# Layer-2 row splitting for the final aggregation: packed bf16 parts with the casts shared between the Scalar and Vector engines

A Trainium2 kernel in raw Bass, reviewed for correctness before it was run.

## The reference

~~~python
import numpy as np
import jax
import jax.numpy as jnp
def _softmax(x, axis=-1):
    return jax.nn.softmax(x, axis=axis)
def _gelu(x):
    return jax.nn.gelu(x, approximate=True)
def _silu(x):
    return jax.nn.silu(x)
def _sigmoid(x):
    return jax.nn.sigmoid(x)
def _layernorm(x, axis=-1, eps=1e-05):
    m = jnp.mean(x, axis=axis, keepdims=True)
    v = jnp.var(x, axis=axis, keepdims=True)
    return (x - m) / jnp.sqrt(v + eps)
def _scatter_add(tgt, idx, src, axis=0):
    return tgt.at[idx].add(src)
def _segment_sum(src, seg, n):
    return jax.ops.segment_sum(src, seg, n)
kernel_name = 'mk_gnn_preln_d2_gnn_r8_53c5c5'
def setup_inputs(seed: int=0):
    np.random.seed(seed)
    _w = jnp.asarray
    def _rec_inputs():
        import jax
        import jax.numpy as jnp
        _gk = jax.random.key(seed)
        x = -0.000202 + 1 * jax.random.normal(jax.random.fold_in(_gk, 1), (12500, 64), jnp.float32)
        _s = jax.random.randint(jax.random.fold_in(_gk, 2), (200000,), 0, 12500, jnp.int32)
        _d = jax.random.randint(jax.random.fold_in(_gk, 3), (200000,), 0, 12500, jnp.int32)
        _loop = jnp.arange(12500, dtype=jnp.int32)
        src = jnp.concatenate([_s, _d, _loop])
        dst = jnp.concatenate([_d, _s, _loop])
        _o = jnp.argsort(dst, stable=True)
        src = src[_o]
        dst = dst[_o]
        edge_type_65 = jax.random.randint(jax.random.fold_in(_gk, 13), (412500,), 0, 65, jnp.int32)
        return (x, src, dst, edge_type_65)
    x, src, dst, edge_type_65 = _rec_inputs()
    def _L0_gnn_setup():
        import jax, jax.numpy as jnp
        import numpy as np
        N_SRC = 12500
        N_DST = 12500
        N_EDGES = 200000
        D = 64
        key = jax.random.key(seed)
        k1, k2, k3 = jax.random.split(key, 3)
        src_emb = jax.random.normal(k1, (N_SRC, D), dtype=jnp.float32)
        edge_src = jax.random.randint(k2, (N_EDGES,), 0, N_SRC, dtype=jnp.int64)
        edge_dst = jax.random.randint(k3, (N_EDGES,), 0, N_DST, dtype=jnp.int64)
        return {'src_emb': src_emb, 'edge_src': edge_src, 'edge_dst': edge_dst, 'n_dst': N_DST}
    _L0_gnn_all = _L0_gnn_setup()
    _L0_gnn_in = {k: v for k, v in _L0_gnn_all.items() if k in ()}
    del _L0_gnn_all
    def _L1_gnn_setup():
        import jax, jax.numpy as jnp
        import numpy as np
        N, E, D, R, L = (6250, 75000, 64, 65, 2)
        def _rgcn_conv(x, src, dst, edge_type, W_r, W_root, b):
            n, d = x.shape
            r = W_r.shape[0]
            seg = dst * r + edge_type
            msg = x[src]
            agg = jax.ops.segment_sum(msg, seg, num_segments=n * r).reshape(n, r, d)
            cnt = jax.ops.segment_sum(jnp.ones((msg.shape[0],), x.dtype), seg, num_segments=n * r).reshape(n, r, 1)
            mean = agg / jnp.maximum(cnt, 1.0)
            out = jnp.einsum('nrd,rdk->nk', mean, W_r)
            return out + x @ W_root + b
        key = jax.random.key(seed)
        ks = jax.random.split(key, 10)
        x = jax.random.normal(ks[0], (N, D), dtype=jnp.float32)
        edge_index = jax.random.randint(ks[1], (2, E), 0, N, dtype=jnp.int64)
        edge_type = jax.random.randint(ks[2], (E,), 0, R, dtype=jnp.int64)
        s = 1.0 / np.sqrt(D)
        W = jax.random.normal(ks[3], (L, R, D, D), dtype=jnp.float32) * s
        root = jax.random.normal(ks[4], (L, D, D), dtype=jnp.float32) * s
        bias = jax.random.normal(ks[5], (L, D), dtype=jnp.float32) * 0.01
        res_W = jax.random.normal(ks[6], (L, D, D), dtype=jnp.float32) * s
        res_b = jax.random.normal(ks[7], (L, D), dtype=jnp.float32) * 0.01
        return {'x': x, 'edge_index': edge_index, 'edge_type': edge_type, 'W': W, 'root': root, 'bias': bias, 'res_W': res_W, 'res_b': res_b}
    _L1_gnn_all = _L1_gnn_setup()
    _L1_gnn_in = {k: v for k, v in _L1_gnn_all.items() if k in ('W', 'root', 'bias', 'res_W', 'res_b')}
    del _L1_gnn_all
    return {'x': x, 'src': src, 'dst': dst, 'edge_type_65': edge_type_65, 'L1_gnn_W': _L1_gnn_in['W'], 'L1_gnn_root': _L1_gnn_in['root'], 'L1_gnn_bias': _L1_gnn_in['bias'], 'L1_gnn_res_W': _L1_gnn_in['res_W'], 'L1_gnn_res_b': _L1_gnn_in['res_b']}
def reference(x, src, dst, edge_type_65, L1_gnn_W, L1_gnn_root, L1_gnn_bias, L1_gnn_res_W, L1_gnn_res_b):
    import jax
    import jax.numpy as jnp
    def _L0_gnn_ref(src_emb, edge_src, edge_dst, n_dst):
        import jax, jax.numpy as jnp
        import numpy as np
        N_SRC = 12500
        N_DST = 12500
        N_EDGES = 200000
        D = 64
        n_src = src_emb.shape[0]
        ones = jnp.ones(edge_src.shape[0], dtype=src_emb.dtype)
        out_deg = jax.ops.segment_sum(ones, edge_src, num_segments=n_src)
        in_deg = jax.ops.segment_sum(ones, edge_dst, num_segments=n_dst)
        src_norm = jnp.clip(out_deg, 1.0) ** (-0.5)
        dst_norm = jnp.clip(in_deg, 1.0) ** (-0.5)
        h_src = src_emb * src_norm[:, None]
        msgs = h_src[edge_src]
        agg = jax.ops.segment_sum(msgs, edge_dst, num_segments=n_dst)
        return agg * dst_norm[:, None]
    def _L1_gnn_ref(x, edge_index, edge_type, W, root, bias, res_W, res_b):
        import jax, jax.numpy as jnp
        import numpy as np
        N, E, D, R, L = (6250, 75000, 64, 65, 2)
        def _rgcn_conv(x, src, dst, edge_type, W_r, W_root, b):
            n, d = x.shape
            r = W_r.shape[0]
            seg = dst * r + edge_type
            msg = x[src]
            agg = jax.ops.segment_sum(msg, seg, num_segments=n * r).reshape(n, r, d)
            cnt = jax.ops.segment_sum(jnp.ones((msg.shape[0],), x.dtype), seg, num_segments=n * r).reshape(n, r, 1)
            mean = agg / jnp.maximum(cnt, 1.0)
            out = jnp.einsum('nrd,rdk->nk', mean, W_r)
            return out + x @ W_root + b
        src, dst = (edge_index[0], edge_index[1])
        h = x
        for l in range(W.shape[0]):
            conv = _rgcn_conv(h, src, dst, edge_type, W[l], root[l], bias[l])
            conv = jax.nn.relu(conv)
            res = jax.nn.relu(h @ res_W[l] + res_b[l])
            h = conv + res
        return h
    edge_index = jnp.stack([src, dst])
    h = jnp.maximum(_layernorm(x, axis=-1), 0.0)
    x = x + _L0_gnn_ref(h, src, dst, 12500)
    h = jnp.maximum(_layernorm(x, axis=-1), 0.0)
    x = x + _L1_gnn_ref(h, edge_index, edge_type_65, L1_gnn_W, L1_gnn_root, L1_gnn_bias, L1_gnn_res_W, L1_gnn_res_b)
    return x
_drawn_inputs = setup_inputs
def setup_inputs(seed=0):
    import zlib
    import numpy as np
    out = dict(_drawn_inputs(seed))
    spreads = {}
    factors = {'L1_gnn_bias': 8.0, 'L1_gnn_res_b': 23.448}
    for name, (base, spread) in spreads.items():
        noise = np.random.default_rng([zlib.crc32(name.encode()), seed]).standard_normal(out[name].shape)
        drawn = base * np.exp(spread * noise) if base else spread * noise
        out[name] = jnp.asarray(drawn.astype(out[name].dtype))
    for name, factor in factors.items():
        out[name] = (out[name] * factor).astype(out[name].dtype)
    return out
~~~

## The kernel before

This version passed the check below.

Parts that the change does not touch are left out, as marked.

~~~python
import concourse.bass as bass
from concourse import mybir
from collections import namedtuple
from contextlib import ExitStack
P = 128
W = P // 2
Turn = namedtuple("Turn", "s m n u v y s_half n_half h_half loads gathers then")
class Chain:
    def __init__(self, eng, sem):
        self.eng, self.sem, self.n, self.base = eng, sem, 0, 0
    def __call__(self, ins, wait_alone=None):
        self.n += 1
        ins.then_inc(self.sem, 1)
        if wait_alone:
            wait_alone(self.eng, self.sem, self.base + self.n)
        else:
            self.eng.wait_ge(self.sem, self.base + self.n)
    def enter(self, i, per):
        self.before, self.per = self.n, per
        self.base, self.n = i * per + self.before, 0
    def leave(self, rounds):
        assert self.n == self.per, (self.n, self.per)
# ... lines 23 to 27 left out
def gnn_kernel(nc, N, E, R, D, x, src, dst, etype, rel_W, root, bias, res_W, res_b,
               tile_base, iota_row, part_col, ident_in, step_diff, out):
    f32, bf16, i32 = mybir.dt.float32, mybir.dt.bfloat16, mybir.dt.int32
    ALU, ACT, AX = mybir.AluOpType, mybir.ActivationFunctionType, mybir.AxisListType
    NB = -(-N // P)
    S = NB
    LEFT = left_of(N)
    OFF = P + LEFT
    TAILS = (S,) if LEFT + N % P == P else (S, S + 1)
    NBK = TAILS[-1] + 1
    T = -(-E // (P * S))
    J = 3
    ROOM = (J, 2 * J, 2 * J)
    K = T // J
    SIGNS = 4
    ET = S * T
    FULL = E // P
    REST = E - FULL * P
    CH = -(-(ET + 2 * T) // P)
    ETP = CH * P
    RUN = P + 1
    RX = R + 2
    YW = RX * D
    BANK = 512
    YC = -(-YW // BANK)
    SG = 3
    YG = -(-YC // SG)
    EPS = 1e-5
    KR = K + 2
    KS = K - 3
    BODY = (1, 0, 1, 1, 1, 1, 0, 1, 1, 1)
    BG, BH = sum(BODY), len(BODY)
    BODIES = (NBK - 5) // (BG + BH)
    LEAVE = NBK - 3 - BODIES * (BG + BH)
    LAST = LEAVE // 2 - (1 - LEAVE // 2 % 2)
    Q = 1 + BODIES * BG + LAST
    NH = NBK - 1 - Q
    ALONE = NH - 1 - BODIES * BH - LAST
    ND = P // 2
    CC = 8
    CHUNKS = ND // CC
    FILLS = 2 * CHUNKS
    FC = CC // 2
    NEAR = 4
    NE = NBK + NBK % 2
    BY_DVE = ((1, 1),)
    DVE_EVICTS = len(BY_DVE) * CHUNKS
    ACT_EVICTS = 2 * FILLS - DVE_EVICTS
    GB = 4
    GROUPS = -(-NH // GB)
    FAR_SRC = 1 << 14
    assert T == J * K and S % 2 == 0 and NBK * P * RX < 1 << 24
    assert FC * NBK <= BANK and N + OFF < FAR_SRC and Q % 2 == 0 and ALONE in range(4)
    HP_WORDS = NBK * 3 * D // 2
    XTRA = max(2 * GB * P, HP_WORDS + Q * T - 3 * ETP)
    HP0 = 3 * ETP + XTRA - HP_WORDS
    CELLS = (FULL + (1 if REST else 0) + 1) * P
    ctx = ExitStack()
    with ctx:
        def sb(name, shape, dt):
            return ctx.enter_context(nc.sbuf_tensor(name, shape, dt))
        def pb(name):
            return ctx.enter_context(nc.psum_tensor(name, [P, BANK], f32))
        def sem(name):
            return ctx.enter_context(nc.semaphore(name))
        h0_table = nc.dram_tensor("h0_table", [NBK * P, D], f32, kind="Internal").ap()
        y_table = [nc.dram_tensor(f"y_table{l}", [NBK * P * RX, D], f32, kind="Internal").ap()
                   for l in range(2)]
        key_row = nc.dram_tensor("key_row", [1 + ETP, P], f32, kind="Internal").ap()
        dump = nc.dram_tensor("dump", [P, 2, 16], f32, kind="Internal").ap()
# ... lines 98 to 171 left out
        QB = -(-NBK // 4)
        block_parts = [(b, min(b + QB, NBK)) for b in range(0, NBK, QB)]
        PARTS = len(block_parts)
# ... lines 175 to 186 left out
        def t_buf(n):
            t_at[0] += n
            assert t_at[0] <= 3 * YW // 2
            return w_scr[:, t_at[0] - n:t_at[0]]
        head_g, head_b = t_buf(CH).bitcast(i32), t_buf(CH).bitcast(i32)
        head_lo = t_buf(CH).bitcast(bf16).rearrange("p (c b) -> p c b", b=2)
# ... lines 193 to 203 left out
        h_cols = edges[:, HP0:HP0 + HP_WORDS].bitcast(bf16).rearrange("p (h c) -> p h c", c=3 * D)
        counts = scr[:, 0:NBK * P // 2].bitcast(bf16)
        LO_WORDS, HI_WORDS = CC * P // 2, CC * NE // 2
        far_at = (CHUNKS - NEAR) * LO_WORDS
# ... lines 208 to 215 left out
        def counts_at(half, f):
            at = half * ND + f * FC
            return counts[:, at * NBK:(at + FC) * NBK]
        small = flat(same_more).bitcast(f32)
        slots_in = small[:, 0:4 * D].bitcast(i32).rearrange("p (v a d) -> p v a d", v=2, a=2)
        slot_miss, slot_src = small[:, 4 * D:5 * D], small[:, 5 * D:6 * D]
        slot_i, slot_lo, slot_hi = (small[:, k * D:(k + 1) * D].bitcast(i32) for k in (6, 7, 8))
        node_lo = flat(rr)[:, 0:2 * D].bitcast(bf16).rearrange("p (v c b) -> p v c b", v=2, b=2)
        node_hi = flat(rr)[:, 2 * D:4 * D].bitcast(bf16).rearrange("p (v c b) -> p v c b", v=2, b=2)
        RC, OC = J * K * (D + 1), J * K * W
        odd_home = (w_raw[:, :], w_scr, w_scr)
        assert RC + OC <= YW
        def rows_of(l, u):
            if u == 0 or ROOM[l] == J:
                return rows
            return odd_home[l][:, 0:RC].rearrange("p (j k d) -> p j k d", j=J, k=K)
        def onehot_of(l, u):
            if u == 0 or ROOM[l] == J:
                return onehot
            return odd_home[l][:, RC:RC + OC].rearrange("p (j k n) -> p j k n", j=J, k=K)
        parts_b = [scr[:, v * K * 4 * D:(v + 1) * K * 4 * D].rearrange("p (k a d) -> p k a d", k=K, a=4)
                   for v in range(2)]
        def upper_half(ap):
            return ap.bitcast(bf16).rearrange("p k (d b) -> p k d b", b=2)[:, :, :, 1]
        onehot_b = flat(onehot).bitcast(bf16).rearrange("p (u j k n) -> p u j k n", u=2, j=J, k=K)
        def idx_of(l, u, j):
            return idx_st[:, u * J + j, :]
        g_at = [0]
        def g_buf(n):
            g_at[0] += n
            return flat(onehot)[:, g_at[0] - n:g_at[0]]
        g_eq, g_dup, g_below, g_target_b = (g_buf(P) for _ in range(4))
        g_rows, g_old, g_new, g_block = (g_buf(D + 1) for _ in range(4))
        g_target, g_rank, g_cnt = (g_buf(1) for _ in range(3))
        g_edge, g_idx = g_buf(3).bitcast(i32), g_buf(3).bitcast(i32)
        TILES = FULL + (1 if REST else 0)
        BEYOND = 1 << 23
        FAR = 1 << 22
        sums_table = [None] + [nc.dram_tensor(f"sums_table{l}", [NBK * P, D + 1], f32, kind="Internal").ap()
                               for l in range(3)]
        cells_of = {name: nc.dram_tensor(f"{name}_cells", [CELLS], i32, kind="Internal").ap()
                    for name in ("src", "dst")}
        slot_table = nc.dram_tensor("slot_table", [GROUPS * GB * P, 2 * D], i32, kind="Internal").ap()
        col_table = nc.dram_tensor("col_table", [2, P, ETP], i32, kind="Internal").ap()
        pair_table = nc.dram_tensor("pair_table", [NB * P * R, 1], f32, kind="Internal").ap()
        sums_ps = [pb(f"sums_ps{i}") for i in range(2)]
        y_ps = [pb(f"y_ps{i}") for i in range(2)]
        t_ps = ctx.enter_context(nc.psum_tensor("t_ps", [P, 2 * BANK], bf16))
# ... lines 264 to 318 left out
        sq_read = sem("sq_read")
        sq_ready = sem("sq_ready")
        part_ready, rest_ready = sq_ready, sq_read
        rows_centred = sem("rows_centred")
        xc_ready = sem("xc_ready")
        sq_in = sem("sq_in")
        sq_out = sem("sq_out")
        h0_ready = sem("h0_ready")
        h0_saved = sem("h0_saved")
        w_loaded = [sem(f"w_loaded{l}") for l in range(2)]
        b_loaded = [sem(f"b_loaded{l}") for l in range(2)]
        w_ready = [sem(f"w_ready{l}") for l in range(2)]
        passed = sem("passed")
        out_saved = sem("out_saved")
        rows_split = sem("rows_split")
        gathered = [[[sem(f"gathered{l}{u}{j}") for j in range(J)] for u in range(2)] for l in range(3)]
        idx_staged = [sem(f"idx_staged{l}") for l in range(3)]
        onehot_ready = [sem(f"onehot_ready{l}") for l in range(3)]
        agg_done = [sem(f"agg_done{l}") for l in range(3)]
        sums_read = [sem(f"sums_read{l}") for l in range(3)]
        block_done = [sem(f"block_done{l}") for l in range(3)]
        block_read = [sem(f"block_read{l}") for l in range(3)]
        h_ready = [sem(f"h_ready{l}") for l in range(3)]
        hT_done = [sem(f"hT_done{l}") for l in range(2)]
        hT_ready = [sem(f"hT_ready{l}") for l in range(2)]
        y_done = [sem(f"y_done{l}") for l in range(2)]
        y_read = [sem(f"y_read{l}") for l in range(2)]
        y_saved = [[sem(f"y_saved{l}{k}") for k in range(2)] for l in range(2)]
        slots_saved = [sem(f"slots_saved{v}") for v in range(2)]
        rr_loaded = [None] + [[sem(f"rr_loaded{l}{k}") for k in range(2)] for l in (1, 2)]
        key_loaded = [sem(f"key_loaded{j}") for j in range(J)]
        key_used = sem("key_used")
        block = ctx.enter_context(nc.Block())
        N_CONST = 5
        LACK = [max(0, min(K, (S - 1) * T + (j + 1) * K - TILES)) for j in range(J)]
        HEAD = P - OFF % P
        XF = (N - HEAD) // P
        XR = N - HEAD - XF * P
        EVAC = 4
        TG = -(-CH // EVAC)
        assert XF + 2 + (XR > 0) == NBK and YG == 3
        def y_cols(c):
            return min(BANK, YW - c * BANK)
        def group_cols(g):
            return min(SG * BANK, YW - g * SG * BANK)
        Y_AFTER = ((), (0, 1), range(2, YG))
        def turns_from(i, s, m, kinds, then):
            out = []
            for k, gathers in enumerate(kinds):
# ... lines 368 to 372 left out
                s, m = s + gathers, m + 1
            return out
        def body_turns(i):
            return turns_from(i, 1, 1, BODY, BODY[0])
        FIRST = turns_from(0, 0, 0, (1,), BODY[0] if BODIES else 1)[0]
        LEAVING = turns_from(0, 1 + BODIES * BG, 1 + BODIES * BH, (1,) + (0,) * ALONE + (1,) * (LAST - 1), 0)
        def spread_root_at(n):
            return 2 * n + 2
        def wait_alone(eng, sem, value):
            eng.wait_ge(sem, value)
# ... lines 383 to 612 left out
        def _(pool):
# ... lines 614 to 641 left out
            def gather_heads(g):
                for k in range(members(g)):
                    b = Q + 1 + g * GB + k
                    pool.indirect_dma_start(
                        out=rows_at[:, g % 2, k, :], out_offset=None,
                        in_=cells_of["dst"].rearrange("(r c) -> r c", c=P),
                        in_offset=bass.IndirectOffsetOnAxis(ap=tau[:, b:b + 1], axis=0)).then_inc(row_landed[g % 2], 16)
            def find_starts(g):
                n = members(g)
# ... lines 651 to 696 left out
            with pool.If(in_windows == 1):
                for l in range(3):
# ... lines 699 to 705 left out
                    def gather_group(s, u, j, tiles):
                        q = s * J + j
                        wait_alone(pool, idx_staged[l], q + 1)
                        wait_alone(pool, rows_split if l == 2 else agg_done[l], q + 1)
                        for k in range(tiles):
                            pool.indirect_dma_start(
                                out=rows_of(l, u)[:, j, k, 0:D], out_offset=None, in_=table,
                                in_offset=bass.IndirectOffsetOnAxis(ap=idx_of(l, u, j)[:, k:k + 1], axis=0))\
                                .then_inc(gathered[l][u][j], 16)
                    with pool.Fori(0, S // 2 - 1 if l else Q // 2) as i:
                        for u in range(2):
# ... lines 717 to 759 left out
        def _(act):
# ... lines 761 to 773 left out
            act.wait_ge(heads_summed, 1)
            nc.scalar.activation(head_cnt, sums_ps[0][:, 0:NBK], ACT.Copy).then_inc(heads_copied, 1)
            act.wait_ge(heads_summed, 2)
            nc.scalar.activation(head_sum[0:NBK, :], sums_ps[1][0:NBK, 0:P], ACT.Copy).then_inc(heads_copied, 1)
            act.wait_ge(heads_summed, 3)
            nc.scalar.activation(tau, sums_ps[0][:, 0:NBK], ACT.Copy).then_inc(tau_ready, 1)
            nc.scalar.activation(tau_base, sums_ps[0][:, 0:NBK], ACT.Copy, scale=float(P)).then_inc(tau_ready, 1)
            for n, (b0, b1) in enumerate(block_parts):
                act.wait_ge(xc_ready, n + 1)
# ... lines 783 to 798 left out
            def stage(l, s, u, j):
                q0 = s * T + j * K
                idx = pair_i if l else src_i
                of = idx[:, q0:q0 + K] if isinstance(s, int) else idx[:, bass.ds(q0, K)]
                nc.scalar.activation(idx_of(l, u, j), of, ACT.Copy).then_inc(idx_staged[l], 1)
            def read_sums(l, s, par):
                act.wait_ge(agg_done[l], s * J + ROOM[l])
                act.wait_ge(block_done[l], s + 1)
                held = P if l == 2 else D + 1
# ... lines 808 to 813 left out
            def emit_y(l, s, u, i, parts=range(YG), copied=False):
                for g in parts:
# ... lines 816 to 819 left out
                    for c in range(g * SG, min(g * SG + SG, YC)):
                        act.wait_ge(y_done[l], s * YC + c + 1)
                        o = (c - g * SG) * BANK
                        nc.scalar.activation(ystage[:, n % 2, o:o + y_cols(c)],
                                             y_ps[c % 2][:, 0:y_cols(c)], ACT.Copy).then_inc(y_read[l], 1)
            act.wait_ge(flag_ready, 1)
            in_windows = act.value_load(flag[0:1, 0:1], min_val=0, max_val=1)
            with act.If(in_windows == 1):
# ... lines 828 to 838 left out
                for j in range(J):
                    stage(0, 0, 0, j)
                nc.scalar.activation(tick[:, 0:1], eps[:, :], ACT.Copy).then_inc(sums_read[0], 1)
                nc.scalar.activation(col[:, 3:4], eps[:, :], ACT.Copy).then_inc(y_read[0], 1)
                turn(2, key_col)
                turn(3, pair_i)
                def cast_rows():
                    for a in range(3):
                        for n, (b0, b1) in enumerate(block_parts):
                            if a:
                                act.wait_ge(rest_ready, PARTS + (a - 1) * PARTS + n + 1)
                            elif HP0 + b1 * 3 * D // 2 > ETP + XTRA:
                                act.wait_ge(cols_saved, 32)
                            nc.scalar.activation(h_cols[:, b0:b1, a * D:(a + 1) * D], xc[:, b0:b1, :], ACT.Copy)\
                              .then_inc(part_ready, 1)
                def act_turn(now):
# ... lines 855 to 893 left out
                copy_hT(0, n, n % 2)
                emit_y(0, n, n % 2, n // 2, copied=True)
                for l in (1, 2):
                    ahead = ROOM[l] // J
                    act.wait_ge(agg_done[l], J)
                    for s in range(ahead):
                        for j in range(J):
                            stage(l, s, s, j)
                    nc.scalar.activation(tick[:, l:l + 1], eps[:, :], ACT.Copy).then_inc(sums_read[l], 1)
                    if l < 2:
                        nc.scalar.activation(col[:, 3:4], eps[:, :], ACT.Copy).then_inc(y_read[l], 1)
                    def act_step(i, u, last=False):
                        s = i * 2 + u
                        more = not isinstance(s, int) or s + ahead < S
                        def stage_ahead(j):
                            if more:
                                act.wait_ge(rows_split if l == 2 else agg_done[l], s * J + j + 1 + ROOM[l])
                                stage(l, s + ahead, (u + ahead) % 2, j)
                        read_sums(l, s, 1 - u)
                        stage_ahead(0)
                        stage_ahead(1)
                        if l < 2:
                            emit_y(l, s, u, i, Y_AFTER[1])
                        stage_ahead(2)
                        if last:
                            read_sums(l, S, 1)
                        if l < 2:
                            emit_y(l, s, u, i, Y_AFTER[2])
                        if last and l < 2:
                            for s in TAILS:
                                emit_y(l, s, s % 2, S // 2)
# ... lines 925 to 929 left out
            with act.Else():
                for l in range(2):
                    nc.scalar.activation(col[:, 3:4], eps[:, :], ACT.Copy).then_inc(y_read[l], 1)
                    def finish_act(s, u, i):
                        if l == 0:
# ... lines 935 to 943 left out
        def _(pe):
# ... lines 945 to 965 left out
            for c in range(CH):
                ins = nc.tensor.matmul(sums_ps[0][:, 0:NBK], head_oh_lo[:, c, :], head_oh_hi[:, c, 0:NBK],
                                       start=c == 0, stop=c == CH - 1)
            ins.then_inc(heads_summed, 1)
# ... lines 970 to 1038 left out
            with pe.If(in_windows == 1):
                clear_sums(1, D + 1, stop=True).then_inc(agg_done[0], ROOM[0])
                turn(2, "key", f_key)
                turn(3, "pair", f_pair)
# ... lines 1043 to 1045 left out
                def add_tiles(s, u, j, half, k0, k1):
                    if k0 == 0:
# ... lines 1048 to 1050 left out
                        pe.wait_ge(onehot_ready[0], s * J + j + 1)
                        pe.wait_ge(gathered[0][u][j], half * (16 * K) + 16 * K)
                    for k in range(k0, k1):
                        c = column_of(j * K + k, T, LEFT)
# ... lines 1055 to 1108 left out
                THIRDS = [(0, 4), (4, 8), (8, K)] if K > 8 else [(0, 1), (1, 2), (2, K)]
# ... lines 1110 to 1158 left out
                for l in (1, 2):
                    width = D
                    held = P if l == 2 else D + 1
                    clear_sums(1, held, stop=True).then_inc(agg_done[l], ROOM[l])
                    nc.tensor.transpose(t_ps[:, 0:P], ident_b[:, :], ident_b[:, :]).then_inc(block_done[l], 1)
                    if l < 2:
# ... lines 1165 to 1167 left out
                    def sum_step(i, u, last=False):
                        s = i * 2 + u
                        for j in range(J):
                            q = s * J + j
                            tiles = K - LACK[j] if last else K
                            if j == 0:
                                pe.wait_ge(sums_read[l], s + 1)
                                clear_sums(u, held)
                            ends = last and j == J - 1
                            if l < 2 and j and not ends:
                                transform(l, s, Y_AFTER[j - 1][1:])
                            pe.wait_ge(onehot_ready[l], q + 1)
                            if l == 2:
                                pe.wait_ge(rows_split, q + 1 + ROOM[l])
                            else:
                                pe.wait_ge(gathered[l][u][j], i * (16 * K) + 16 * tiles)
                            for k in range(tiles):
                                c = column_of(j * K + k, T, LEFT)
                                if l == 2:
                                    tile = parts_b[(u + j) % 2][:, k, :, :].rearrange("p a d -> p (a d)")\
                                        .bitcast(bf16).rearrange("p (d b) -> p d b", b=2)[:, :, 1]
                                    for a in (0, P):
                                        ins = nc.tensor.matmul(sums_ps[u][:, c:c + W], tile[:, a:a + P],
                                                               onehot_b[:, u, j, k, :], start=False, stop=False)
                                    continue
                                ins = nc.tensor.matmul(sums_ps[u][0:width, c:c + W], rows_of(l, u)[:, j, k, 0:width],
                                                       onehot_of(l, u)[:, j, k, :], start=False, stop=False)
                            if j == J - 1:
                                ins = clear_sums(u, held, start=False, stop=True)
                            ins.then_inc(agg_done[l], 1)
                            if j == 0:
                                turn_block(l, s, u)
                            if ends:
                                if l < 2:
                                    transform(l, s, Y_AFTER[j - 1][1:])
                                turn_block(l, S, 0)
                            if l < 2:
                                transform(l, s, Y_AFTER[j][0:1])
# ... lines 1206 to 1215 left out
            with pe.Else():
                for kind in range(4):
                    cols = D + 1 if kind else 1
                    def add_tile(t):
                        pe.wait_ge(g_idx_ready, kind * TILES + t + 1)
                        nc.tensor.transpose(sums_ps[0][:, 0:P], g_target_b, ident[:, :])\
                          .then_inc(g_turned, 1)
                        pe.wait_ge(g_eq_ready, kind * TILES + t + 1)
                        pe.wait_ge(g_rows_ready, kind * TILES + t + 1)
                        nc.tensor.matmul(sums_ps[1][:, 0:cols], g_eq, g_rows[:, D + 1 - cols:D + 1],
                                         start=True, stop=True).then_inc(g_summed, 1)
                    with pe.Fori(0, FULL) as t:
# ... lines 1228 to 1241 left out
        def _(dve):
            V = nc.vector
# ... lines 1244 to 1265 left out
            step(V.scalar_tensor_tensor(in_win, f_rel, 0.0, ordered, ALU.is_ge, ALU.mult))
            V.scalar_tensor_tensor(in_win, f_rel, W - 1.0, in_win, ALU.is_le, ALU.mult).then_inc(win_ready, 1)
            step(V.tensor_scalar(head_g, raw["next"].rearrange("p (c e) -> p c e", e=P)[:, :, P - 1], float(OFF), None,
                                 ALU.add))
# ... lines 1270 to 1286 left out
            dve.wait_ge(loaded["type"], 48)
            V.scalar_tensor_tensor(f_key, raw["dst"], float(R), raw["type"], ALU.mult, ALU.add).then_inc(f_ready["key"], 1)
            step(V.tensor_scalar(f_src, f_src, float(NBK * P - 1), float(RX), ALU.min, ALU.mult))
            dve.wait_ge(f_ready["key"], 1)
# ... lines 1291 to 1302 left out
            dve.wait_ge(sq_read, len(block_parts))
            V.tensor_scalar(nrm[:, 0, 0:NBK], nrm[:, 0, 0:NBK], 1.0 / D, None, ALU.mult).then_inc(sq_in, 1)
            dve.wait_ge(win_summed, 1)
            step(V.tensor_reduce(win_cnt[:, :], block_ps[0:1, 0:P], AX.X, ALU.add))
# ... lines 1307 to 1326 left out
            for b0, b1 in block_parts:
                V.scalar_tensor_tensor(xc[:, b0:b1, :], xc[:, b0:b1, :], 0.0,
                                       nrm[:, 3, b0:b1].unsqueeze(2).to_broadcast([P, b1 - b0, D]),
                                       ALU.max, ALU.mult).then_inc(h0_ready, 1)
            dve.wait_ge(over_summed, 1)
            step(V.tensor_reduce(col[0:1, 0:1], block_ps[0:1, 0:NH], AX.X, ALU.add))
# ... lines 1333 to 1370 left out
            def split_w(l):
                dve.wait_ge(w_loaded[l], 16 * 6)
                to = parts_of[l]
                step(V.tensor_copy(to[:, 0, :], w_raw[:, :]))
                step(V.tensor_tensor(w_raw[:, :], w_raw[:, :], to[:, 0, :], ALU.subtract))
                step(V.tensor_copy(to[:, 1, :], w_raw[:, :]))
                step(V.tensor_tensor(to[0:D, 2, :], w_raw[0:D, :], to[0:D, 1, :], ALU.subtract))
                V.tensor_copy(to[D:P, 2, :], to[D:P, 0, :]).then_inc(w_ready[l], 1)
                dve.wait_ge(w_ready[l], 1)
            def finish_block0(s):
# ... lines 1381 to 1386 left out
                step(V.reciprocal(col[:, 1:2], col[:, 1:2]))
                V.scalar_tensor_tensor(xs, ps[:, 0:D], col[:, 1:2], xs, ALU.mult, ALU.add)\
                 .then_inc(block_read[0], 1)
                wait_alone(dve, block_read[0], s + 2)
# ... lines 1391 to 1393 left out
                step(V.reciprocal(col[:, 2:3], col[:, 2:3]))
                step(V.tensor_scalar(h[:, :], xs, mv[:, 0:1], col[:, 2:3], ALU.subtract, ALU.mult))
                split_h(0, s)
            def finish_block(l, s, stored=False):
# ... lines 1398 to 1416 left out
            def split_step(i, u, last=False):
                s = i * 2 + u
                s_par[0] = u
                take_step(2, s, u)
                for j in range(J):
                    q = s * J + j
                    dve.wait_ge(agg_done[2], q + 1)
                    for k in range(K):
                        at = j * K + k
                        ins = V.tensor_scalar(onehot_b[:, u, j, k, :], iota[:, 0:W], step_rel[:, u, at:at + 1], None,
                                              ALU.is_equal)
                    ins.then_inc(onehot_ready[2], 1)
                    tiles = K - LACK[j] if last else K
                    dve.wait_ge(gathered[2][u][j], i * (16 * K) + 16 * tiles)
                    to = parts_b[(u + j) % 2]
                    dve.wait_ge(agg_done[2], q - 1 + ROOM[2])
                    step(V.tensor_tensor(
                        to[:, :, 0, :], rows_of(2, u)[:, j, :, 0:D],
                        step_val[:, u, j * K:(j + 1) * K].unsqueeze(2).to_broadcast([P, K, D]), ALU.mult))
                    step(V.tensor_tensor(to[:, :, 1, :], to[:, :, 0, :], upper_half(to[:, :, 0, :]), ALU.subtract))
                    V.tensor_tensor(to[:, :, 2, :], to[:, :, 1, :], upper_half(to[:, :, 1, :]), ALU.subtract)\
                     .then_inc(rows_split, 1)
                    if j == 1:
                        finish_block(2, s)
            def split_rows():
                dve.wait_ge(h0_saved, H0_SAVED)
                for a in range(2):
                    for n, (b0, b1) in enumerate(block_parts):
                        dve.wait_ge(part_ready, PARTS + a * PARTS + n + 1)
                        V.tensor_tensor(xc[:, b0:b1, :], xc[:, b0:b1, :], h_cols[:, b0:b1, a * D:(a + 1) * D],
                                        ALU.subtract).then_inc(rest_ready, 1)
            def x_of(at):
                return x_sb[:, at, :] if isinstance(at, int) else x_sb[:, bass.ds(at, 1), :].rearrange("p a d -> p (a d)")
            def ask_deg_root(deg_ap):
                V.tensor_scalar_max(col[:, 0:1], deg_ap, 1.0).then_inc(sq_in, 1)
            def add_to_x(at, root):
                xs = x_of(at)
                dve.wait_ge(sq_out, root)
                step(V.reciprocal(col[:, 1:2], col[:, 1:2]))
                step(V.scalar_tensor_tensor(xs, agg[:, :], col[:, 1:2], xs, ALU.mult, ALU.add), wait_alone)
                step(V.bn_stats(stats[:, :], xs), wait_alone)
                V.bn_aggr(mv[:, :], stats[:, :]).then_inc(sq_in, 1)
            def norm_x(n, at, root):
                dve.wait_ge(sq_out, root)
                step(V.reciprocal(col[:, 2:3], col[:, 2:3]))
                step(V.tensor_scalar(h[:, :], x_of(at), mv[:, 0:1], col[:, 2:3], ALU.subtract, ALU.mult))
                split_h(0, n)
            def take_gathered(s):
# ... lines 1465 to 1473 left out
            def match_slots(m, v, loads):
# ... lines 1475 to 1477 left out
                step(V.tensor_scalar(slot_miss, slots_in[:, v, 0, :], node_now[:, :], None, ALU.is_equal, ALU.add,
                                     accum_out=edge_cnt[:, v:v + 1]))
                step(V.tensor_scalar(slot_miss, slot_miss, -float(FAR_SRC), float(FAR_SRC + OFF), ALU.mult, ALU.add))
                V.tensor_tensor(slot_src, slot_miss, slots_in[:, v, 1, :], ALU.add).then_inc(slots_used, 1)
            def split_slots(m, v):
# ... lines 1483 to 1486 left out
                step(V.tensor_single_scalar(slot_hi, slot_i, 7, ALU.arith_shift_right))
                step(V.tensor_copy(node_lo[:, v, :, :], slot_lo.unsqueeze(2).to_broadcast([P, D, 2])))
                step(V.tensor_copy(node_hi[:, v, :, :], slot_hi.unsqueeze(2).to_broadcast([P, D, 2])))
            def chunk_onehots(m, v, k):
                if not isinstance(m, int) or m:
                    dve.wait_ge(hist_put, m * FILLS - FILLS + 2 * k + 2)
                for to, of, n in ((lo_oh, node_lo, ND), (hi_oh, node_hi, NE // 2)):
                    ins = V.tensor_tensor(
                        to[k].rearrange("p k (n b) -> p k n b", b=2),
                        iota[:, 0:2 * n].rearrange("p (n b) -> p n b", b=2).unsqueeze(1).to_broadcast([P, CC, n, 2]),
                        of[:, v, k * CC:(k + 1) * CC, :].unsqueeze(2).to_broadcast([P, CC, n, 2]), ALU.is_equal)
                ins.then_inc(hist_oh_ready, 1)
            def evict(m, k):
# ... lines 1500 to 1507 left out
            with dve.If(in_windows == 1):
# ... lines 1509 to 1569 left out
                if BODIES:
                    with dve.Fori(0, BODIES) as i:
                        step.enter(i, BG * 17 + (BH - BG) * 8 + BH * 7)
                        for now in body_turns(i):
                            dve_turn(now)
                        step.leave(BODIES)
                for now in LEAVING:
                    dve_turn(now)
                take_counted(NH - 1)
                add_to_x(NH + Q, spread_root_at(Q + NH) - 1)
                norm_x(Q + NH - 1, NH + Q, spread_root_at(Q + NH))
                take_gathered(Q)
                ask_deg_root(edge_cnt[:, 2:3])
                add_to_x(Q, spread_root_at(Q + NH) + 1)
                norm_x(Q + NH, Q, spread_root_at(Q + NH) + 2)
                split_w(1)
                dve.wait_ge(cols_back, 32)
                for l in (1, 2):
                    V.tensor_copy(col[:, 0:1], eps[:, :]).then_inc(h_ready[l], 1)
                    V.tensor_copy(tick[:, 3 + l:4 + l], eps[:, :]).then_inc(block_read[l], 1)
                    if l == 2:
                        V.tensor_copy(col[:, 1:2], eps[:, :]).then_inc(rows_split, ROOM[l])
                        dve.wait_ge(gathered[2][0][0], 16 * K)
                        for to in parts_b:
                            step(V.memset(to[:, :, 3, :], 0.0))
                        with dve.Fori(0, S // 2 - 1) as i:
                            s_half[0] = i
                            step.enter(i, 2 * (4 + 2 * J))
                            for u in range(2):
                                split_step(i, u)
                            step.leave(S // 2 - 1)
                        s_half[0] = None
                        for u in range(2):
                            split_step(S // 2 - 1, u, u == 1)
                        for s in TAILS:
                            finish_block(l, s)
                        continue
                    with dve.Fori(0, S // 2) as i:
                        s_half[0] = i
                        step.enter(i, 2 * (7 + 2 * J))
                        for u in range(2):
                            s = i * 2 + u
                            s_par[0] = u
# ... lines 1613 to 1626 left out
            with dve.Else():
                step.n, step.base = n_before, 0
                dve.wait_ge(h0_saved, H0_SAVED)
                V.memset(scr[:, :], 0.0).then_inc(zeros_ready, 1)
                dve.wait_ge(zeros_ready, 1)
                g_chain = Chain(dve, g_step)
# ... lines 1633 to 1636 left out
                for kind in range(4):
# ... lines 1638 to 1640 left out
                    def add_tile(t):
                        dve.wait_ge(edges_loaded[kind], (t + 1) * 48)
                        e_src, e_dst, e_type = (g_edge[:, a:a + 1] for a in range(3))
                        if kind == 0:
                            g_chain(V.scalar_tensor_tensor(g_target, e_dst, float(R), e_type, ALU.mult, ALU.add))
                        else:
                            g_chain(V.tensor_scalar(g_target, e_dst, float(OFF), None, ALU.add))
                        if kind == 1:
                            g_chain(V.tensor_scalar(g_idx[:, 1:2], e_src, float(OFF), None, ALU.add))
                        if kind >= 2:
                            g_chain(V.scalar_tensor_tensor(g_idx[:, 2:3], e_dst, float(R), e_type,
                                                           ALU.mult, ALU.add))
                            g_chain(V.tensor_scalar(g_rank, e_src, float(OFF), float(RX), ALU.add, ALU.mult))
                            g_chain(V.tensor_tensor(g_idx[:, 1:2], g_rank, e_type, ALU.add))
                        V.tensor_copy(g_target_b, g_target.to_broadcast([P, P])).then_inc(g_idx_ready, 1)
                        dve.wait_ge(g_turned, kind * TILES + t + 1)
                        g_chain(V.tensor_scalar(g_eq, sums_ps[0][:, 0:P], g_target, None, ALU.is_equal))
                        g_chain(V.tensor_tensor(g_dup, g_eq, g_below, ALU.mult))
                        g_chain(V.tensor_reduce(g_rank, g_dup, AX.X, ALU.add))
                        g_chain(V.tensor_scalar(g_rank, g_rank, 1.0, float(BEYOND), ALU.min, ALU.mult))
# ... lines 1661 to 1695 left out
_NAMES = ["x", "src", "dst", "edge_type_65", "L1_gnn_W", "L1_gnn_root", "L1_gnn_bias", "L1_gnn_res_W",
          "L1_gnn_res_b"]
def layout(N, E):
# ... lines 1699 to 1705 left out
    return {
        "tile_base": np.ascontiguousarray(base.reshape(ch, P).T.astype(np.float32)),
        "iota_row": np.tile(np.arange(2 * P, dtype=np.float32), (P, 1)),
# ... lines 1709 to 1712 left out
def kernel(**inputs):
# ... lines 1714 to 1719 left out
    N, D = inputs["x"].shape
    E = inputs["src"].shape[0]
    for name, a in [(n, inputs[n]) for n in _NAMES] + list(layout(N, E).items()):
        a = _np.ascontiguousarray(a)
        arrays[f"in_{name}"] = a
        args.append(nc.dram_tensor(f"in_{name}", a.shape, _mybir.dt.from_np(a.dtype), kind="ExternalInput").ap())
    args.append(nc.dram_tensor("out_0", (N, D), _mybir.dt.float32, kind="ExternalOutput").ap())
# ... lines 1727 to 1730 left out
~~~

## The change

For the last aggregation (l == 2), each gathered and scaled fp32 row is split into three bf16 parts whose sum restores it. The new version stores the parts densely as bf16 in `parts_b`, in place of strided upper halves of fp32 words padded with a zero fourth slot. The Scalar engine casts `scaled` and `rest` to bf16 while the Vector engine does the multiply and the two subtractions, with `rows_scaled`, `rows_cast` and `rest_ready` passing the work between them. The matmuls then read contiguous operands, the second needs only 64 columns, and the zero fill disappears.

~~~diff
--- before.py
+++ after.py
@@ -232,12 +232,11 @@
         def onehot_of(l, u):
             if u == 0 or ROOM[l] == J:
                 return onehot
             return odd_home[l][:, RC:RC + OC].rearrange("p (j k n) -> p j k n", j=J, k=K)
-        parts_b = [scr[:, v * K * 4 * D:(v + 1) * K * 4 * D].rearrange("p (k a d) -> p k a d", k=K, a=4)
-                   for v in range(2)]
-        def upper_half(ap):
-            return ap.bitcast(bf16).rearrange("p k (d b) -> p k d b", b=2)[:, :, :, 1]
+        scr_b = scr.bitcast(bf16)
+        parts_b = [scr_b[:, v * K * 3 * D:(v + 1) * K * 3 * D].rearrange("p (k d) -> p k d", k=K) for v in range(2)]
+        scaled, rest = [scr[:, (3 + v) * K * D:(4 + v) * K * D].rearrange("p (k d) -> p k d", k=K) for v in range(2)]
         onehot_b = flat(onehot).bitcast(bf16).rearrange("p (u j k n) -> p u j k n", u=2, j=J, k=K)
         def idx_of(l, u, j):
             return idx_st[:, u * J + j, :]
         g_at = [0]
@@ -330,8 +329,11 @@
         w_ready = [sem(f"w_ready{l}") for l in range(2)]
         passed = sem("passed")
         out_saved = sem("out_saved")
         rows_split = sem("rows_split")
+        rows_scaled = sem("rows_scaled")
+        rows_cast = sem("rows_cast")
+        rest_ready = sem("rest_ready")
         gathered = [[[sem(f"gathered{l}{u}{j}") for j in range(J)] for u in range(2)] for l in range(3)]
         idx_staged = [sem(f"idx_staged{l}") for l in range(3)]
         onehot_ready = [sem(f"onehot_ready{l}") for l in range(3)]
         agg_done = [sem(f"agg_done{l}") for l in range(3)]
@@ -905,8 +907,16 @@
                     def act_step(i, u, last=False):
                         s = i * 2 + u
                         more = not isinstance(s, int) or s + ahead < S
                         def stage_ahead(j):
+                            if l == 2:
+                                q = s * J + j
+                                act.wait_ge(rows_scaled, q + 1)
+                                nc.scalar.activation(parts_b[(u + j) % 2][:, :, 0:D], scaled[:, :, :], ACT.Copy)\
+                                  .then_inc(rows_cast, 1)
+                                act.wait_ge(rest_ready, q + 1)
+                                nc.scalar.activation(parts_b[(u + j) % 2][:, :, D:2 * D], rest[:, :, :], ACT.Copy)\
+                                  .then_inc(rows_cast, 1)
                             if more:
                                 act.wait_ge(rows_split if l == 2 else agg_done[l], s * J + j + 1 + ROOM[l])
                                 stage(l, s + ahead, (u + ahead) % 2, j)
                         read_sums(l, s, 1 - u)
@@ -1183,12 +1193,11 @@
                                 pe.wait_ge(gathered[l][u][j], i * (16 * K) + 16 * tiles)
                             for k in range(tiles):
                                 c = column_of(j * K + k, T, LEFT)
                                 if l == 2:
-                                    tile = parts_b[(u + j) % 2][:, k, :, :].rearrange("p a d -> p (a d)")\
-                                        .bitcast(bf16).rearrange("p (d b) -> p d b", b=2)[:, :, 1]
-                                    for a in (0, P):
-                                        ins = nc.tensor.matmul(sums_ps[u][:, c:c + W], tile[:, a:a + P],
+                                    for a0, a1 in ((0, P), (P, 3 * D)):
+                                        ins = nc.tensor.matmul(sums_ps[u][0:a1 - a0, c:c + W],
+                                                               parts_b[(u + j) % 2][:, k, a0:a1],
                                                                onehot_b[:, u, j, k, :], start=False, stop=False)
                                     continue
                                 ins = nc.tensor.matmul(sums_ps[u][0:width, c:c + W], rows_of(l, u)[:, j, k, 0:width],
                                                        onehot_of(l, u)[:, j, k, :], start=False, stop=False)
@@ -1429,13 +1438,17 @@
                     tiles = K - LACK[j] if last else K
                     dve.wait_ge(gathered[2][u][j], i * (16 * K) + 16 * tiles)
                     to = parts_b[(u + j) % 2]
                     dve.wait_ge(agg_done[2], q - 1 + ROOM[2])
-                    step(V.tensor_tensor(
-                        to[:, :, 0, :], rows_of(2, u)[:, j, :, 0:D],
-                        step_val[:, u, j * K:(j + 1) * K].unsqueeze(2).to_broadcast([P, K, D]), ALU.mult))
-                    step(V.tensor_tensor(to[:, :, 1, :], to[:, :, 0, :], upper_half(to[:, :, 0, :]), ALU.subtract))
-                    V.tensor_tensor(to[:, :, 2, :], to[:, :, 1, :], upper_half(to[:, :, 1, :]), ALU.subtract)\
+                    dve.wait_ge(rows_split, q + ROOM[2])
+                    V.tensor_tensor(
+                        scaled[:, :, :], rows_of(2, u)[:, j, :, 0:D],
+                        step_val[:, u, j * K:(j + 1) * K].unsqueeze(2).to_broadcast([P, K, D]), ALU.mult)\
+                     .then_inc(rows_scaled, 1)
+                    dve.wait_ge(rows_cast, q * 2 + 1)
+                    V.tensor_tensor(rest[:, :, :], scaled[:, :, :], to[:, :, 0:D], ALU.subtract).then_inc(rest_ready, 1)
+                    dve.wait_ge(rows_cast, q * 2 + 2)
+                    V.tensor_tensor(to[:, :, 2 * D:3 * D], rest[:, :, :], to[:, :, D:2 * D], ALU.subtract)\
                      .then_inc(rows_split, 1)
                     if j == 1:
                         finish_block(2, s)
             def split_rows():
@@ -1588,14 +1601,11 @@
                     V.tensor_copy(col[:, 0:1], eps[:, :]).then_inc(h_ready[l], 1)
                     V.tensor_copy(tick[:, 3 + l:4 + l], eps[:, :]).then_inc(block_read[l], 1)
                     if l == 2:
                         V.tensor_copy(col[:, 1:2], eps[:, :]).then_inc(rows_split, ROOM[l])
-                        dve.wait_ge(gathered[2][0][0], 16 * K)
-                        for to in parts_b:
-                            step(V.memset(to[:, :, 3, :], 0.0))
                         with dve.Fori(0, S // 2 - 1) as i:
                             s_half[0] = i
-                            step.enter(i, 2 * (4 + 2 * J))
+                            step.enter(i, 2 * 4)
                             for u in range(2):
                                 split_step(i, u)
                             step.leave(S // 2 - 1)
                         s_half[0] = None
~~~

## The check

The check is the build for the chip, then a run in the instruction-level simulator with its race detector on. The run must end, and the outputs must be finite and agree with the reference within bounds. The ways it can end:

A. it passes
B. a data race: two accesses to the same memory (SBUF, PSUM or DRAM) that nothing orders, a PSUM bank conflict among them
C. a semaphore race: a wait that different increments can meet, or an increment or clear that is not ordered with a wait and can change what the wait sees
D. deadlock or hang: instructions wait on each other for ever, whether the build finds the cycle, the simulator stops, or the run times out
E. NaN or inf turns up in an output or on the way
F. wrong values: finite, but they differ from the reference by more than the check allows
G. a read of memory that was never written or still holds another tile's data, or an access out of bounds
H. the build refuses the kernel: no space, an operand or instruction that the hardware rules do not allow, or a check of the builder such as low-precision accumulation
I. the chip stops the program with an error

## The review, before the run

**Sizes.** E = 412500 and S = 98 give T = 33 and K = 11. `parts_b` takes 2·K·3·D bf16, which is 2112 words. `scaled` starts at 3·K·D = 2112 and `rest` ends at 5·K·D = 3520. The old layout used 5632 words of `scr`, so this fits without overlap.

**Matmul operands.** Columns 0:128 add parts 0 and 1 to PSUM partitions 0–127. Columns 128:192 add part 2 to partitions 0–63. This is the old sum without the zero slot, so dropping the memset is safe.

**Buffer reuse in layer 2.** q = 6i + 3u + j has the parity of u + j, so `parts_b[(u + j) % 2]` alternates.
- DVE waits `agg_done[2]` ≥ q − 1 + 6. That covers PE group q − 2, the last reader of this buffer.
- ACT casts only after `rows_scaled` ≥ q + 1, which DVE posts after that wait.
- `scaled` is rewritten only after ACT's casts of q − 1, because DVE waited for `rows_cast` 2(q − 1) + 2.
- `rest` is protected by `dve.wait_ge(rows_split, q + ROOM[2])`, with `rows_split` starting at 6.
- PE waits `rows_split` ≥ q + 1 + 6, which follows both casts and the last subtraction.

**Order of waits in layer 2.** ACT's `read_sums` for step s needs only PE groups of step s − 1 and that step's block turn. No cycle appears there.

**Step counts.** Two chained steps per j disappear, so `2 * (4 + 2 * J)` becomes `2 * 4`. This is consistent.

**Semaphore names.** This place deserves the least trust. `rest_ready` is already a name in `gnn_kernel`: `part_ready, rest_ready = sq_ready, sq_read`. The change adds `rest_ready = sem("rest_ready")` further down in the same scope. The engine functions are defined later and close over the variable, so every use now sees the new semaphore, including the older uses in `cast_rows` and `split_rows`.

The older pair counted on the alias. `sq_read` already stands at PARTS when they run; `dve.wait_ge(sq_read, len(block_parts))` shows that count. ACT therefore waits `act.wait_ge(rest_ready, PARTS + (a - 1) * PARTS + n + 1)`. The new semaphore starts at 0, while `part_ready` still has its offset through `sq_ready`.

With NBK about 99 or 100, QB = 25 and PARTS = 4:
1. ACT with a = 0 casts four parts, taking `part_ready` from 4 to 8.
2. DVE with a = 0 waits for 5 to 8, subtracts, and takes the new `rest_ready` from 0 to 4.
3. ACT with a = 1, n = 0 waits for `rest_ready` ≥ 4 + 0 + 0 + 1 = 5.
4. DVE with a = 1, n = 0 waits for `part_ready` ≥ 4 + 4 + 0 + 1 = 9, which needs the cast ACT is holding.

`rest_ready` stays at 4 and `part_ready` at 8. Both engines are in-order, so neither moves again. No other visible code adds to `rest_ready` before layer 2, and layer 2 comes after this point on both engines.

The missing counts make ACT wait longer, not shorter, so this place shows no data race before the stop. If it did get past, the eight increments from `split_rows` would also let layer 2's `act.wait_ge(rest_ready, q + 1)` pass early. That lies behind the stop.

**Remaining doubts.** `scr.bitcast(bf16)` is applied to the whole tensor, where other lines slice first; a builder refusal there is possible. Three more semaphores look affordable. The stop sits in the `in_windows == 1` branch, which this random graph is evidently meant to take.

Chances: A 3%, B 1%, C 2%, D 90%, E 0.5%, F 1%, G 0.5%, H 2%, I 0%.

Forecast: D

## The result

The version deadlocked.

~~~text
DeadlockException: Deadlock detected!
simulate(): machine quiescent with 29 timeline(s) still parked — deadlock:
  core 0 I-15693: parked on SemWait { wait: SyncWait { sync_type: semaphore, id: 168, ant_name: Some("sq_ready"), wait_mode: sem_ge_imm, wait_value: Some(9), wait_reg: None }, receive_overhead_ns: 7 }
  core 0 I-15695: parked on DeviceAcquire { device: Engine { engine: DVE, component: WAIT_STAGE }, role: OTHER, parts: DeviceParts { mask: 65535, mode: 0 } }
  core 0 I-15697: parked on DeviceAcquire { device: Engine { engine: DVE, component: WAIT_STAGE }, role: OTHER, parts: DeviceParts { mask: 65535, mode: 0 } }
  core 0 I-15699: parked on DeviceAcquire { device: Engine { engine: DVE, component: WAIT_STAGE }, role: OTHER, parts: DeviceParts { mask: 65535, mode: 0 } }
  core 0 I-15701: parked on DeviceAcquire { device: Engine { engine: DVE, component: WAIT_STAGE }, role: OTHER, parts: DeviceParts { mask: 65535, mode: 0 } }
  core 0 I-15703: parked on DeviceAcquire { device: Engine { engine: DVE, component: WAIT_STAGE }, role: OTHER, parts: DeviceParts { mask: 65535, mode: 0 } }
  core 0 I-15705: parked on DeviceAcquire { device: Engine { engine: DVE, component: WAIT_STAGE }, role: OTHER, parts: DeviceParts { mask: 65535, mode: 0 } }
  core 0 I-15707: parked on DeviceAcquire { device: Engine { engine: DVE, component: WAIT_STAGE }, role: OTHER, parts: DeviceParts { mask: 65535, mode: 0 } }
  core 0 I-15709: parked on DeviceAcquire { device: Engine { engine: DVE, component: WAIT_STAGE }, role: OTHER, parts: DeviceParts { mask: 65535, mode: 0 } }
  core 0 I-15714: parked on DeviceAcquire { device: Engine { engine: DVE, component: ISSUE_QUEUE }, role: OTHER, parts: DeviceParts { mask: 65535, mode: 0 } }
  core 0 I-157: parked on SemWait { wait: SyncWait { sync_type: semaphore, id: 232, ant_name: Some("y_read0"), wait_mode: sem_ge_imm, wait_value: Some(4), wait_reg: None }, receive_overhead_ns: 0 }
  core 0 I-2826: parked on SemWait { wait: SyncWait { sync_type: semaphore, id: 211, ant_name: Some("agg_done0"), wait_mode: sem_ge_reg, wait_value: None, wait_reg: Some("Pool_tmp_2821") }, receive_overhead_ns: 8 }
  core 0 I-4134: parked on SemWait { wait: SyncWait { sync_type: semaphore, id: 186, ant_name: Some("rest_ready"), wait_mode: sem_ge_imm, wait_value: Some(5), wait_reg: None }, receive_overhead_ns: 8 }
  core 0 I-4136: parked on DeviceAcquire { device: Engine { engine: Activation, component: WAIT_STAGE }, role: OTHER, parts: DeviceParts { mask: 65535, mode: 0 } }
  core 0 I
~~~

## The repair

A later version passed the same check. Against the failing version:

~~~diff
--- before.py
+++ after.py
@@ -326,19 +326,19 @@
         h0_saved = sem("h0_saved")
         w_loaded = [sem(f"w_loaded{l}") for l in range(2)]
         b_loaded = [sem(f"b_loaded{l}") for l in range(2)]
         w_ready = [sem(f"w_ready{l}") for l in range(2)]
         passed = sem("passed")
         out_saved = sem("out_saved")
         rows_split = sem("rows_split")
         rows_scaled = sem("rows_scaled")
         rows_cast = sem("rows_cast")
-        rest_ready = sem("rest_ready")
+        rows_rest = sem("rows_rest")
         gathered = [[[sem(f"gathered{l}{u}{j}") for j in range(J)] for u in range(2)] for l in range(3)]
         idx_staged = [sem(f"idx_staged{l}") for l in range(3)]
         onehot_ready = [sem(f"onehot_ready{l}") for l in range(3)]
         agg_done = [sem(f"agg_done{l}") for l in range(3)]
         sums_read = [sem(f"sums_read{l}") for l in range(3)]
         block_done = [sem(f"block_done{l}") for l in range(3)]
         block_read = [sem(f"block_read{l}") for l in range(3)]
         h_ready = [sem(f"h_ready{l}") for l in range(3)]
         hT_done = [sem(f"hT_done{l}") for l in range(2)]
@@ -907,19 +907,19 @@
                     def act_step(i, u, last=False):
                         s = i * 2 + u
                         more = not isinstance(s, int) or s + ahead < S
                         def stage_ahead(j):
                             if l == 2:
                                 q = s * J + j
                                 act.wait_ge(rows_scaled, q + 1)
                                 nc.scalar.activation(parts_b[(u + j) % 2][:, :, 0:D], scaled[:, :, :], ACT.Copy)\
                                   .then_inc(rows_cast, 1)
-                                act.wait_ge(rest_ready, q + 1)
+                                act.wait_ge(rows_rest, q + 1)
                                 nc.scalar.activation(parts_b[(u + j) % 2][:, :, D:2 * D], rest[:, :, :], ACT.Copy)\
                                   .then_inc(rows_cast, 1)
                             if more:
                                 act.wait_ge(rows_split if l == 2 else agg_done[l], s * J + j + 1 + ROOM[l])
                                 stage(l, s + ahead, (u + ahead) % 2, j)
                         read_sums(l, s, 1 - u)
                         stage_ahead(0)
                         stage_ahead(1)
                         if l < 2:
@@ -1439,19 +1439,19 @@
                     dve.wait_ge(gathered[2][u][j], i * (16 * K) + 16 * tiles)
                     to = parts_b[(u + j) % 2]
                     dve.wait_ge(agg_done[2], q - 1 + ROOM[2])
                     dve.wait_ge(rows_split, q + ROOM[2])
                     V.tensor_tensor(
                         scaled[:, :, :], rows_of(2, u)[:, j, :, 0:D],
                         step_val[:, u, j * K:(j + 1) * K].unsqueeze(2).to_broadcast([P, K, D]), ALU.mult)\
                      .then_inc(rows_scaled, 1)
                     dve.wait_ge(rows_cast, q * 2 + 1)
-                    V.tensor_tensor(rest[:, :, :], scaled[:, :, :], to[:, :, 0:D], ALU.subtract).then_inc(rest_ready, 1)
+                    V.tensor_tensor(rest[:, :, :], scaled[:, :, :], to[:, :, 0:D], ALU.subtract).then_inc(rows_rest, 1)
                     dve.wait_ge(rows_cast, q * 2 + 2)
                     V.tensor_tensor(to[:, :, 2 * D:3 * D], rest[:, :, :], to[:, :, D:2 * D], ALU.subtract)\
                      .then_inc(rows_split, 1)
                     if j == 1:
                         finish_block(2, s)
             def split_rows():
                 dve.wait_ge(h0_saved, H0_SAVED)
                 for a in range(2):
                     for n, (b0, b1) in enumerate(block_parts):
~~~

## Which parts matter

Each of these was run through the same check:

- only the part of the repair at lines 335 to 335 (from `rest_ready = sem("rest_ready")`) of the failing version: failed with a data race ("RaceCondition: Single-core race (core 0) / WRITE(scr) without proper synchronization with prior op READ(scr) which is Activation instruction #5285, but this WRITE is only synchronized with Activation instructions through #5284. / Prior Instruction I-7024 : ACT Activation wait:S[sq_read]>=R[Activation_tmp_7019] out=[dt.bfloat16@scr_set+64:[[13312, 128], [192, 11], [1, 64]]] in=[dt.float32@scr_set+2816:[[6656, 128], [1, 704]], 0, 1, 0] func=ActivationFunctionType.Copy  update:S[rows_cast]++1")
- the repair without its part at lines 916 to 916 (from `act.wait_ge(rest_ready, q + 1)`) of the failing version: failed with a data race ("RaceCondition: Single-core race (core 0) / WRITE(scr) without proper synchronization with prior op READ(scr) which is Activation instruction #5285, but this WRITE is only synchronized with Activation instructions through #5284. / Prior Instruction I-7024 : ACT Activation wait:S[sq_read]>=R[Activation_tmp_7019] out=[dt.bfloat16@scr_set+64:[[13312, 128], [192, 11], [1, 64]]] in=[dt.float32@scr_set+2816:[[6656, 128], [1, 704]], 0, 1, 0] func=ActivationFunctionType.Copy  update:S[rows_cast]++1")
- the repair without its part at lines 1448 to 1448 (from `V.tensor_tensor(rest[:, :, :], scaled[:, :, :], to[:, :, 0:D], ALU.sub`) of the failing version: deadlocked, as before

## Why

**The fault.** `gnn_kernel` already had `part_ready, rest_ready = sq_ready, sq_read`. The change added `rest_ready = sem("rest_ready")` further down in the same scope. The engine functions are defined after that line and look the name up when they run, so the older uses in `cast_rows` (ACT) and `split_rows` (DVE) also moved to the new semaphore.

Those older uses counted on the alias. `sq_read` already stands at PARTS from earlier work, as `dve.wait_ge(sq_read, len(block_parts))` shows. The new semaphore starts at 0, while the wait in `cast_rows` still contains the offset: `PARTS + (a - 1) * PARTS + n + 1`.

**The arithmetic.** PARTS is 4. DVE's wait `PARTS + a * PARTS + n + 1` gives 9 at a = 1, n = 0. ACT's wait gives 5 at a = 1, n = 0. These are the two values in the tool text: `sq_ready` at 9 on I-15693 and `rest_ready` at 5 on I-4134.

**Code order.**
- ACT issues four casts for a = 0, then the fifth cast behind `rest_ready` ≥ 5.
- DVE issues four subtractions for a = 0, then the fifth behind `sq_ready` ≥ 9.

DVE passes its waits for 5 to 8 and makes four increments, so `rest_ready` stands at 4 and `sq_ready` at 8. ACT's fifth cast now needs a fifth increment of `rest_ready`, which only DVE's fifth subtraction gives. That subtraction needs `sq_ready` at 9, which only ACT's fifth cast gives. With the alias, DVE's first subtraction would already have brought the semaphore to 4 + 1 = 5. The queued Activation and DVE instructions sit behind these two. The waits on `y_read0` and `agg_done0` fit the same stop, but the list is cut off.

**The repair.** It renames the new semaphore to `rows_rest` in three places, and the runs show that both changed uses are needed besides the declaration.
- The declaration alone restores the alias for `cast_rows` and `split_rows`, and the deadlock goes. Layer 2 then waits and increments on `sq_read`, which holds 4 + 8 = 12 by then. `act.wait_ge(rest_ready, q + 1)` can pass early, since the count runs 12 ahead, and ACT reads `rest` before DVE has written it. The race names that read: 2816 is 4·K·D with K = 11 and D = 64, the start of `rest`. The waited semaphore is `sq_read`.
- The repair without the ACT wait at line 916 gives the same race, because that wait still looks at `sq_read`.
- The repair without the DVE increment at line 1448 deadlocks. By the code, nothing then raises `rows_rest`, so ACT's wait for 1 cannot be met. The message of that run is not printed, so its place of stopping is inferred.

The repair is a cure: the older pair has its offset back, and layer 2 has a counter that starts at 0. The packed `parts_b`, the 128 + 64 column matmuls, `rows_scaled`, `rows_cast` and `step.enter(i, 2 * 4)` are unchanged in the version that passed.

**Not settled.** The lines that raise `sq_ready` and `sq_read` before `cast_rows` are left out. Their starting value of 4 is inferred from the visible waits and the tool's numbers.

## On a chip

The chip would hang as well, because the two waits are real semaphore waits, and the increment each one needs stands behind the other. This rests on the code and on the Trainium skill's "Debugging Trainium Hangs", which names an unsatisfiable set of semaphore waits as a cause of kernel hangs; no run on a chip is shown.

## The review in hindsight

The review was right. The step that decided it was to check whether the new name was already taken: "`rest_ready` is already a name in `gnn_kernel`". It then worked the older waits through with the counter at 0 and arrived at 5 for ACT and 9 for DVE, the values in the tool text.

It also said that counts left by `split_rows` would let the layer 2 wait pass early if the stop were passed. The two race runs show that kind of failure, with `sq_read` carrying the extra counts. The review's figure of eight was for the new semaphore; through the alias it is 12. No real flaw appears.

## What to carry to other kernels

When a change adds a semaphore, search the whole scope for its name, aliases made by tuple assignment included. In Python a later assignment redirects every function that closes over the name and is called after it, also those the diff does not touch. Waits with an added offset count on increments from earlier work, so for each one check which semaphore carries those increments. When two uses share a counter, check both directions: missing counts can deadlock, and counts left over can let a wait pass early and give a data race.
